# A change to a kernel

A Trainium2 kernel in raw Bass. Each change is traced through the code before it is run; then its result is given, and at the end why.

## The inputs

From the reference program:

~~~python
kernel_name = 'mk_adaln_d1_jaxref_r4_9b2dc8'
~~~

The reference program's inputs, by name, type and shape:

~~~text
L0_attn_x: float32 [4, 512, 512]
L0_attn_ln1_g: float32 [512]
L0_attn_ln1_b: float32 [512]
L0_attn_ln2_g: float32 [512]
L0_attn_ln2_b: float32 [512]
L0_attn_tm_decay: float32 [512]
L0_attn_tm_first: float32 [512]
L0_attn_tm_mk: float32 [1, 1, 512]
L0_attn_tm_mv: float32 [1, 1, 512]
L0_attn_tm_mr: float32 [1, 1, 512]
L0_attn_Wk: float32 [512, 512]
L0_attn_Wv: float32 [512, 512]
L0_attn_Wr: float32 [512, 512]
L0_attn_Wo: float32 [512, 512]
L0_attn_cm_mk: float32 [1, 1, 512]
L0_attn_cm_mr: float32 [1, 1, 512]
L0_attn_Wkey: float32 [2048, 512]
L0_attn_Wval: float32 [512, 2048]
L0_attn_Wcr: float32 [512, 512]
L0_ffn_Wsh_up: float32 [2, 512, 256]
L0_ffn_Wsh_down: float32 [2, 256, 512]
L0_ffn_Wrt_up: float32 [16, 512, 256]
L0_ffn_Wrt_down: float32 [16, 256, 512]
L0_ffn_W_router: float32 [512, 16]
L0_c: float32 [4, 512]
L0_wmod: float32 [512, 3072]
~~~

## The kernel

This version passes the check below. Parts that the changes do not touch are left out, as marked.

~~~python
from contextlib import ExitStack
import concourse.bass as bass
from concourse import mybir
F32 = mybir.dt.float32
F32R = mybir.dt.float32r
BF16 = mybir.dt.bfloat16
I32 = mybir.dt.int32
U16 = mybir.dt.uint16
ALU = mybir.AluOpType
ACT = mybir.ActivationFunctionType
AX = mybir.AxisListType
P = 128
H = 512
KT = H // P
NB = 4
T = 512
TT = T // P
NT = NB * TT
F = 4 * H
MF = F // P
# ... lines 21 to 24 left out
NS = NB * T * 2 // P + NE
FULL = NB * T * 2 // P
NSX = NS + 4
# ... lines 28 to 31 left out
SB = 2
# ... lines 33 to 47 left out
def adaln_block(nc, x_d, c_d, wmod_d, vecs_d, wtm_d, wcm_d, wrt_d, wex_d, out_d):
    top = ExitStack()
    with top:
        def sem(name):
            return top.enter_context(nc.semaphore(name))
        def sbuf(stack, name, shape, dt=F32):
            return stack.enter_context(nc.sbuf_tensor(name, shape, dt))
        def psum(stack, name, shape, dt=F32):
            return stack.enter_context(nc.psum_tensor(name, shape, dt))
# ... lines 57 to 61 left out
        xs_s = nc.dram_tensor("xs_s", (NSX * P, H), F32).ap()
        ys_s = nc.dram_tensor("ys_s", (NSX * P, H), F32).ap()
# ... lines 64 to 86 left out
        wmod = sbuf(overlay, "wmod", [P, 6, KT, H])
# ... lines 88 to 119 left out
        modt = sbuf(overlay, "modt", [NB, 2, H])
# ... lines 121 to 123 left out
        mm_ps = [psum(ps1, f"mm_ps{i}", [P, 512]) for i in range(4)]
# ... lines 125 to 190 left out
        base8 = sbuf(ph3, "base8", [P, SB * TT, H])
# ... lines 192 to 242 left out
        s_wmod = [sem(f"s_wmod{i}") for i in range(6)]
        s_csil = sem("s_csil")
        s_modps = sem("s_modps")
        s_modsb = sem("s_modsb")
        s_modst = sem("s_modst")
        s_stage = [sem("s_stage0"), sem("s_stage1")]
        s_whi = sem("s_whi")
        s_wlo = sem("s_wlo")
# ... lines 251 to 254 left out
        s_nm2 = sem("s_nm2")
        s_nm3 = sem("s_nm3")
        s_h0 = sem("s_h0")
# ... lines 258 to 270 left out
        s_ke = sem("s_ke")
# ... lines 272 to 287 left out
        s_dve = sem("s_dve")
# ... lines 289 to 293 left out
        s_up = sem("s_up")
        s_gelu = sem("s_gelu")
        s_midhi = sem("s_midhi")
        s_midlo = sem("s_midlo")
# ... lines 298 to 316 left out
        s_txhi = sem("s_txhi")
        s_txlo = sem("s_txlo")
# ... lines 319 to 338 left out
        s_silo = sem("s_silo")
# ... lines 340 to 361 left out
        for b in range(NB):
# ... lines 363 to 365 left out
            elif b:
# ... lines 367 to 376 left out
        used_by = {"K": s_kw, "V": s_vm, "R": s_rw, "S": s_sr, "O": s_x2}
# ... lines 378 to 382 left out
        w_of = {"K": wkv_w[:, 0], "V": wkv_w[:, 1], "R": wro_w[:, 0], "O": wro_w[:, 1], "S": wro_w[:, 2]}
        w_load_order = ["K", "V", "R", "O", "S"]
        raw_order = [("K", 0), ("V", 0)]
        for b in range(NB):
# ... lines 387 to 389 left out
            if b + 1 < NB:
                raw_order += [("K", b + 1), ("V", b + 1)]
# ... lines 392 to 411 left out
        def gathered_lower(t):
            return (s_base, 16 * (SB * TT + SOON)) if t < SOON else (s_bsl, 16 * (NT - LATE + NB + NT - SOON))
# ... lines 414 to 419 left out
        def dn_of(t):
            return dn_ps[t % 4] if t < SB * TT else dn5_ps[(t - SB * TT) % 6]
        def ex_free():
            last = (NB - 1) * MF
# ... lines 424 to 427 left out
        def cm_free():
            return [mm_count("K", NB - 1, 3), mm_count("V", NB - 1, 3), mm_count("R", NB - 1, 3),
# ... lines 430 to 457 left out
            if b:
                return xkr[:, n % 2], s_xkr[n % 2], 16 * (n // 2)
            if k < 2:
                return xkr[:, k], s_xkr[k], 16
            return raw[:, k - 2], s_h0r[k - 2], 16 * (NT // 2 + 1)
        def bank_free(eng, s, b, j):
            before = [u for u in order1[:order1.index((s, b, j))] if u[2] == j]
            if before:
                s0, b0, _ = before[-1]
                eng.wait_ge(used_by[s0], b0 * 4 + j + 1)
# ... lines 468 to 476 stand in the diff
                    if b:
                        sp.wait_ge(s_h0st[j], 16 * b)
                        sp.wait_ge(s_hn, hn_count(1, b - 1, j))
                    sp.dma_start(xb[:, j], x_d[t]).then_inc(s_x[j], 16)
            def load_bc(b):
                if b == 1:
                    sp.wait_ge(s_bc, 32)
                    sp.wait_ge(s_modst, 32)
                sp.wait_ge(s_h0, TT * b)
                sp.dma_start(ca_bc[:, :], mod_s[1, b:b + 1, :].partition_broadcast(P)).then_inc(s_bc, 16)
                sp.dma_start(sa_bc[:, :], mod_s[0, b:b + 1, :].partition_broadcast(P)).then_inc(s_bc, 16)
            def load_half(n, src):
                if n >= 2:
                    sp.wait_ge(s_whi, n - 1)
                    sp.wait_ge(s_wlo, n - 1)
                sp.dma_start(stage[:, n % 2], src).then_inc(s_stage[n % 2], 16)
# ... lines 493 to 498 stand in the diff
            sp.dma_start(wrt[:, :, :], wrt_d).then_inc(s_bc, 16)
            for i in row_order[2:]:
                sp.dma_start(wmod[:, i], wmod_d[i]).then_inc(s_wmod[i], 16)
            load_tm(2)
            load_tm(3)
            def store_h0(b, tiles=range(TT)):
                for j in tiles:
                    t = b * TT + j
                    sp.wait_ge(s_h0, t + 1)
                    sp.dma_start(h0_s[t], xb[:, j]).then_inc(s_h0st[j], 16)
# ... lines 509 to 546 left out
            sp.wait_ge(s_ke, 3)
# ... lines 548 to 626 left out
            def store_x4(t):
                sp.wait_ge(s_x4, t + 1)
                rows = out_d[t] if SB * TT <= t < LATE else x4_s[t]
# ... lines 630 to 634 left out
            def load_ht(b):
                for i in range(2):
                    sp.wait_ge(s_h5Tst[i], 32 * (b + 1))
                if b == 0:
                    sp.wait_ge(s_kk, (NB - 1) * MF + 12)
                elif b == 1:
                    sp.wait_ge(s_kvt, TT)
                elif b == 2:
                    sp.wait_ge(s_up, KT)
                else:
                    sp.wait_ge(s_dn, SB * TT)
# ... lines 646 to 653 left out
            def load_unit(u):
                sp.wait_ge(*ex_free()[u])
                sp.dma_start(ex_raw[:, u, 1], wex_d[u]).then_inc(s_wmod[u], 16)
# ... lines 657 to 721 left out
            pairs = sp.value_load(tend[0:1, NE:NE + 1], min_val=NE // 2, max_val=NS // 2)
            with sp.Fori(0, pairs) as i:
                pair(i)
            store_y(pairs * 2, 0, pairs * 2 + 1 + AHEAD)
            sp.wait_ge(s_yst[0], pairs * 16 + 32)
            sp.sem_inc(s_end, 1)
            sp.wait_ge(s_yst[1], pairs * 16 + 16)
            sp.sem_inc(s_end, 1)
            for t in [*range(SB * TT), *range(LATE, NT)]:
                sp.wait_ge(s_o4, t + 1)
                sp.dma_start(out_d[t], g1b[:, t]).then_inc(s_out, 16)
            sp.wait_ge(s_out, 16 * (NB + SB * TT + NT - LATE))
            sp.wait_ge(s_bsl, 16 * (NT - LATE + NB + NT - SOON + LATE - SB * TT))
        @block.tensor
        def _(pe):
            def modulation(i, bank):
                pe.wait_ge(s_wmod[i], 16)
                for k in range(KT):
                    mm = pe.matmul(bank[0:NB, :], cT[:, k, :], wmod[:, i, k, :], start=k == 0, stop=k == KT - 1)
                mm.then_inc(s_modps, 1)
            def first_rows(i):
                pe.wait_ge(s_wmod[i], 16)
                for k in range(KT):
                    mm = pe.matmul(raw_ps[i][:, :], cT[:, k, 0:1].to_broadcast([P, P]), wmod[:, i, k, :],
                                   start=k == 0, stop=k == KT - 1)
                mm.then_inc(s_modps, 1)
            def turn(kind, b, blocks=range(KT)):
                for k in blocks:
# ... lines 750 to 753 left out
                    for j in range(TT):
                        mm = pe.transpose(tp_ps[k % 2][:, j, :], hn[:, j, k * P:(k + 1) * P], ident[:, :])
                    mm.then_inc(s_tp, 1)
            def turn_by_tile(kind, b, blocks):
                for k in blocks:
                    if turned(kind, b, k) > 2:
                        pe.wait_ge(s_hT, turned(kind, b, k) - 2)
                for j in range(TT):
                    pe.wait_ge(s_hn, hn_count(kind, b, j))
                    for k in blocks:
                        mm = pe.transpose(tp_ps[k % 2][:, j, :], hn[:, j, k * P:(k + 1) * P], ident[:, :])
                        if j == TT - 1:
                            mm.then_inc(s_tp, 1)
            def channels_out(s, b, tiles=range(KT)):
                m_ = mix[:, mix_slot(s, b)]
                if b == 0:
                    n = 2 * (w_load_order.index(s) + 1)
                    pe.wait_ge(s_whi, n)
                    pe.wait_ge(s_wlo, n)
                for m in tiles:
                    bank_free(pe, s, b, m)
                    for k in range(KT):
# ... lines 776 to 779 left out
                        mm = mm3(pe, mm_ps[m][:, :], w, [m_[:, i, k, :] for i in range(2)],
                                 k == 0, k == KT - 1)
                    mm.then_inc(s_mm, 1)
            def tokens_out(s, b, tiles=range(TT)):
                if b == 0:
                    n = 2 * (w_load_order.index(s) + 1)
                    pe.wait_ge(s_whi, n)
                    pe.wait_ge(s_wlo, n)
                m_ = rw if s == "O" else mix[:, mix_slot(s, b)]
                for j in tiles:
                    bank_free(pe, s, b, j)
                    for k in range(KT):
                        if j == 0:
                            if s == "O":
                                pe.wait_ge(s_rwhi, b * KT + k + 1)
                                pe.wait_ge(s_rwlo, b * KT + k + 1)
                            else:
                                pe.wait_ge(s_mhi, split_count(s, b, k))
                                pe.wait_ge(s_mlo, split_count(s, b, k))
                        a = [m_[:, i, k, j * P:(j + 1) * P] for i in range(2)]
                        mm = mm3(pe, mm_ps[j][:, :], a, [w_of[s][:, i, k, :] for i in range(2)],
                                 k == 0, k == KT - 1)
                    mm.then_inc(s_mm, 1)
            pe.wait_ge(s_const, 2)
# ... lines 804 to 819 stand in the diff
                else:
                    pe.wait_ge(s_hT, turned(1, 0, KT - 1))
                    modulation(3, tp_ps[0][:, :, :].rearrange("p j c -> p (j c)"))
                channels_out("V", b, [2])
                if b:
                    turn(2, b - 1, [2, 3])
                else:
                    modulation(4, tp_ps[1][:, :, :].rearrange("p j c -> p (j c)"))
                channels_out("V", b, [3])
                channels_out("R", b)
                if b == 0:
# ... lines 831 to 845 left out
            def key(g):
                b, m = divmod(g, MF)
# ... lines 848 to 854 left out
                if b == 0 and m % KT == 0:
                    pe.wait_ge(s_whi, 10 + 2 * (u + 1))
                    pe.wait_ge(s_wlo, 10 + 2 * (u + 1))
                if g >= 2:
                    pe.wait_ge(s_silo, g - 1)
                for k in range(KT):
# ... lines 861 to 864 left out
                    mm = mm3(pe, kk_ps[g % 2][:, :], w, [xk[:, i, k, :] for i in range(2)], k == 0, k == KT - 1)
                mm.then_inc(s_kk, 1)
            def value(g):
                b, m = divmod(g, MF)
                u = 2 * (m // KT) + 1
                if b == 0 and m % KT == 0:
                    pe.wait_ge(s_whi, 10 + 2 * (u + 1))
                    pe.wait_ge(s_wlo, 10 + 2 * (u + 1))
                pe.wait_ge(s_sihi, g + 1)
                pe.wait_ge(s_silo, g + 1)
                if g == 0:
                    pe.wait_ge(s_sr, NT)
                for j in range(TT):
# ... lines 878 to 880 left out
                    mm = mm3(pe, kv_ps[j][:, :], a, [cm_unit(u)[:, i, m % KT, :] for i in range(2)],
                             m == 0, m == MF - 1)
                mm.then_inc(s_kv, 1)
            def last_values():
                pe.wait_ge(s_sihi, NB * MF)
                pe.wait_ge(s_silo, NB * MF)
                for j in range(TT):
                    for g in (NB * MF - 2, NB * MF - 1):
                        m = g % MF
                        a = [silu[:, g % NSILU, i, j * P:(j + 1) * P] for i in range(2)]
                        w = [cm_unit(2 * (m // KT) + 1)[:, i, m % KT, :] for i in range(2)]
                        mm = mm3(pe, kv_ps[j][:, :], a, w, False, m == MF - 1)
                        if j == TT - 1 and m < MF - 1:
                            mm.then_inc(s_kv, 1)
                    mm.then_inc(s_kvt, 1)
            def turn5(t):
# ... lines 897 to 899 left out
                for k in range(KT):
                    mm = pe.transpose(t5_ps[:, k, :], h5_row(t)[:, k * P:(k + 1) * P], ident[:, :])
                mm.then_inc(s_t5, 1)
            def router(t):
                pe.wait_ge(s_h5T, t + 1)
                for k in range(KT):
                    mm = pe.matmul(rt_ps[:, t, :], h5T_of(t)[:, k, :], wrt[:, k, :], start=k == 0, stop=k == KT - 1)
                mm.then_inc(s_rt, 1)
# ... lines 908 to 915 left out
            for g in range(NB * MF):
                b, m = divmod(g, MF)
# ... lines 918 to 929 left out
                if g >= 2 and m:
                    value(g - 2)
                if b:
                    if m == 4:
                        turn5(t + 1)
                    if m == 5:
                        router(t + 1)
                        turn5(t + 3)
                    if m == 6:
                        router(t + 3)
# ... lines 940 to 965 stand in the diff
                    pe.wait_ge(s_wlo, 30)
                for j in tiles:
                    t = b * TT + j
                    if 0 in parts:
                        if t == SB * TT:
                            pe.wait_ge(s_g4, pairs * 2 + 1)
                            pe.wait_ge(s_tmhi, pairs * 2 + 1)
                            pe.wait_ge(s_tmlo, pairs * 2 + 1)
                            pe.wait_ge(s_y4, pairs * 2 + 1 + AHEAD)
                        if t >= SB * TT:
                            if t >= SB * TT + 6:
                                pe.wait_ge(s_gsh, t - 5)
                        elif t >= 4:
# ... lines 979 to 981 left out
                    for k in parts:
                        if j == 0:
                            pe.wait_ge(s_midhi, b * KT + k + 1)
                            pe.wait_ge(s_midlo, b * KT + k + 1)
                        a = [mid_of(b)[:, i, k, j * P:(j + 1) * P] for i in range(2)]
                        w = [ex_w[:, 1, i, k * H:(k + 1) * H] for i in range(2)]
                        mm = mm3(pe, dn_of(t)[:, :], a, w, k == 0, k == KT - 1)
                    if KT - 1 in parts:
                        mm.then_inc(s_dn, 1)
            def table_row():
                pe.wait_ge(s_col, 1)
                for i in range(2):
                    mm = pe.matmul(tab_ps[:, i], cols[0:NSX, i:i + 1], ident[0:NSX, 0:NSX], start=True, stop=True)
                mm.then_inc(s_tabps, 1)
            last = NT - TT
            first, rest, every = range(KT - 1), [KT - 1], range(KT)
            shared_up(0, [0, 1])
            turn5(last)
            shared_up(0, [2])
            router(last)
            turn5(last + 1)
            shared_up(0, [3])
            router(last + 1)
            turn5(last + 2)
            shared_down(0, [0], [0, 1])
            router(last + 2)
            turn5(last + 3)
            shared_down(0, [0], [2, 3])
            router(last + 3)
            shared_down(0, [1], every)
            shared_down(0, [2], [0, 1])
# ... lines 1013 to 1021 stand in the diff
            def turn_x(par, xs_count):
                pe.wait_ge(s_xs[par], xs_count)
                for k in range(KT):
                    mm = pe.transpose(xs_ps[par][:, k, :], xsb[:, par, k * P:(k + 1) * P], ident[:, :])
                mm.then_inc(s_tx, 1)
            def word_of(q):
                return nc.values_load(tab[0:1, 0, bass.ds(q, 1)], engines=[mybir.EngineType.PE], min_val=0,
                                      max_val=8 * NE - 1,
                                      skip_runtime_bounds_check_because="a word is 9 e + BASE - ERING (e // ERING), e under NE")
            def slot_of(word):
                return nc.s_assert_within(
                    word & 7, 0, RING - 1, skip_runtime_bounds_check_because="the low bits are (.. mod RING)")
            def up(word, r, par, count):
                pe.wait_ge(s_exr, word)
                pe.wait_ge(s_txlo, count)
                for k in range(KT):
# ... lines 1038 to 1040 left out
                    mm = mm3(pe, up4_ps[par][:, 0:H // 2], a, w, k == 0, k == KT - 1)
                mm.then_inc(s_u4, 1)
            def turn_m(par, count):
                pe.wait_ge(s_g4, count)
                for k in range(2):
                    mm = pe.transpose(tm_ps[:, k, :], mb[:, par, k * P:(k + 1) * P], ident[:, :])
                mm.then_inc(s_tm, 1)
            def down(r, par, count, free_count):
                pe.wait_ge(s_tmlo, count)
                pe.wait_ge(s_y4, free_count)
                for k in range(2):
# ... lines 1052 to 1054 left out
                    mm = mm3(pe, dn4_ps[par][:, :], a, w, k == 0, k == 1)
                mm.then_inc(s_d4, 1)
# ... lines 1057 to 1061 left out
            pairs = pe.value_load(tend[0:1, NE:NE + 1], min_val=NE // 2, max_val=NS // 2)
# ... lines 1063 to 1065 left out
            pe.wait_ge(s_gsh, SB * TT - 2)
            up(w0, slot_of(w0), 0, 1)
            shared_down(1, [3], rest)
            pe.wait_ge(s_gsh, SB * TT - 1)
# ... lines 1070 to 1073 left out
                down(slot_of(w0), 0, i * 2 + 1, i * 2 + 1)
                w2 = word_of(i * 2 + 2)
                turn_m(1, i * 2 + 2)
                up(w2, slot_of(w2), 0, i * 2 + 3)
                turn_x(1, i * 16 + 32)
                down(slot_of(w1), 1, i * 2 + 2, i * 2 + 2)
                w3 = word_of(i * 2 + 3)
                turn_m(0, i * 2 + 3)
                return w2, w3
            with pe.Fori(0, pairs) as i:
                held = [pe.snap(kept[k], min_val=0, max_val=8 * NE - 1) for k in range(2)]
# ... lines 1085 to 1093 stand in the diff
        @block.vector
        def _(dve):
            own = Count(s_dve)
            def done(ins):
                dve.wait_ge(s_dve, own.up(ins))
            dve.memset(hT[:, :, 0:1], 0.0).then_inc(s_const, 1)
            dve.wait_ge(s_csil, 1)
            dve.tensor_tensor(cT[:, :, :], cT[:, :, :], sgc[:, :, :], ALU.mult).then_inc(s_csil, 1)
            def aggregated(st, mv, s_out, j0=0, j1=TT):
                for j in range(j0, j1):
                    ins = dve.bn_aggr(mv[:, j], st[:, j])
# ... lines 1105 to 1123 left out
            def first_norm_c(b):
# ... lines 1125 to 1129 left out
                for j in range(TT):
                    dve.scalar_tensor_tensor(out=xb[:, j], in0=xb[:, j], scalar=rs1[:, j:j + 1], in1=shift[:, :],
                                             op0=ALU.mult, op1=ALU.add).then_inc(s_h0, 1)
            def first_norm_d(b):
                if b:
                    dve.wait_ge(s_rs2, b)
                for j in range(TT):
                    dve.wait_ge(s_h0, b * TT + j + 1)
# ... lines 1138 to 1140 left out
            def centred(kind, b):
                mv, rs, nm, s_r, s_out = ((mv2, rs2, nm2, s_rs2, s_nm2) if kind == 1 else
# ... lines 1143 to 1149 left out
            def differences(kind, b, blocks=range(KT)):
                for k in blocks:
# ... lines 1152 to 1154 left out
            def mixed(s, b, k):
                vec = {"K": V_MK, "V": V_MV, "R": V_MR, "X": V_CK, "S": V_CR}[s]
# ... lines 1157 to 1175 left out
            def v_out(b, m):
                n = b * KT + m + 1
                dve.wait_ge(s_e2, n)
                dve.wait_ge(s_mm, mm_count("V", b, m))
                dve.tensor_tensor(eT[:, m, :], mm_ps[m][:, :], eT[:, m, :], ALU.mult).then_inc(s_vm, 1)
# ... lines 1181 to 1185 left out
            def r_out(b, m):
# ... lines 1187 to 1189 left out
                dve.tensor_tensor(eT[:, m, :], mm_ps[m][:, :], eT[:, m, :], ALU.mult).then_inc(s_rw, 1)
# ... lines 1191 to 1194 left out
            def o_out(b, j):
# ... lines 1196 to 1203 left out
                dve.tensor_tensor(x2b[:, j], mm_ps[j][:, :], h0r[:, t % 2], ALU.add).then_inc(s_x2, 1)
            def o_stats(b, j):
# ... lines 1206 to 1212 left out
                elif j == TT - 1:
# ... lines 1214 to 1223 left out
            def gate_floor(i):
                src = modr[:, i]
                dve.wait_ge(s_modsb, row_count(i))
                done(dve.tensor_scalar(modt[:, 0], src, 0.0, 2.0, ALU.is_ge, ALU.mult))
                done(dve.tensor_scalar(modt[:, 1], src, -1.0, 0.25, ALU.mult, ALU.max))
                done(dve.tensor_tensor(modt[:, 1], src, modt[:, 1], ALU.max))
                dve.scalar_tensor_tensor(out=src, in0=modt[:, 0], scalar=-1.0, in1=modt[:, 1],
                                         op0=ALU.add, op1=ALU.mult).then_inc(s_ke, 1)
            first_norm_a(0)
            first_norm_b(0)
            first_norm_c(0)
            first_norm_d(0)
# ... lines 1236 to 1242 stand in the diff
            differences(1, 0, [2])
            mixed_lo("K", 0, 0)
            mixed("K", 0, 2)
            differences(1, 0, [3])
            mixed_lo("K", 0, 1)
            mixed("K", 0, 3)
            mixed_lo("K", 0, 2)
            mixed("V", 0, 0)
            mixed_lo("K", 0, 3)
            for k in range(1, KT):
                mixed("V", 0, k)
                mixed_lo("V", 0, k - 1)
            mixed_lo("V", 0, 3)
            for b in range(NB):
# ... lines 1257 to 1298 left out
                    mixed("X", b - 1, 1)
                    mixed_lo("S", b - 1, 3)
                    r_out(b, 1)
                    rw_lo(b, 0)
                    mixed("X", b - 1, 2)
                    mixed("X", b - 1, 3)
                    r_out(b, 2)
                    rw_lo(b, 1)
                    r_out(b, 3)
                    rw_lo(b, 2)
                    rw_lo(b, 3)
# ... lines 1310 to 1315 stand in the diff
                    rw_lo(b, 1)
                    r_out(b, 3)
                    rw_lo(b, 2)
                    rw_lo(b, 3)
                if more:
                    differences(1, b + 1)
                    mixed("K", b + 1, 0)
                    mixed("K", b + 1, 1)
                    mixed_lo("K", b + 1, 0)
                    mixed("K", b + 1, 2)
                    mixed_lo("K", b + 1, 1)
                    mixed("K", b + 1, 3)
                    mixed_lo("K", b + 1, 2)
                    mixed("V", b + 1, 0)
                    mixed_lo("K", b + 1, 3)
                    o_out(b, 0)
                    mixed("V", b + 1, 1)
                    mixed_lo("V", b + 1, 0)
                    o_stats(b, 0)
                    o_out(b, 1)
                    mixed("V", b + 1, 2)
                    mixed_lo("V", b + 1, 1)
                    o_stats(b, 1)
                    o_out(b, 2)
                    mixed("V", b + 1, 3)
                    mixed_lo("V", b + 1, 2)
                    o_stats(b, 2)
                    mixed_lo("V", b + 1, 3)
# ... lines 1344 to 1370 left out
            def silu_lo(g):
                dve.wait_ge(s_sihi, g + 1)
                dve.tensor_tensor(silu[:, g % NSILU, 1, :], kk_ps[g % 2][:, :], silu[:, g % NSILU, 0, :].bitcast(F32),
                                  ALU.subtract).then_inc(s_silo, 1)
            def post_a(t):
                if t < NT - TT:
                    dve.wait_ge(s_kv, (t // TT + 1) * MF)
# ... lines 1378 to 1385 left out
            def post_c(t):
# ... lines 1387 to 1393 left out
                if t < TT:
                    dve.wait_ge(s_wlo, 26)
# ... lines 1396 to 1475 left out
            for g in range(NB * MF):
                b, m = divmod(g, MF)
                t = (b - 1) * TT
                if m == MF - 1 and b + 1 < NB:
                    xk_lo(b + 1, [0, 1])
                silu_lo(g)
                if m == MF - 1 and b + 1 < NB:
# ... lines 1483 to 1515 left out
            def mid_lo(n):
                b, m = divmod(n, KT)
                dve.wait_ge(s_midhi, n + 1)
                dve.tensor_tensor(mid_of(b)[:, 1, m, :], up_ps[n % 2][:, :], mid_of(b)[:, 0, m, :].bitcast(F32),
                                  ALU.subtract).then_inc(s_midlo, 1)
            def gb_shared(t):
                dve.wait_ge(s_dn, t + 1)
                dve.wait_ge(s_gb, 16 * (t // TT + 1))
                if t < TT:
                    dve.wait_ge(s_x4st[t], 16 * NB)
                if t == TT:
                    dve.wait_ge(s_rt, NT)
                    for i in range(2):
                        dve.wait_ge(s_h5Tst[i], 16 * NT // 2)
                dve.tensor_tensor(base8[:, t], dn_ps[t % 4][:, :], gb_bc[:, :], ALU.mult).then_inc(s_gsh, 1)
# ... lines 1531 to 1599 left out
            def table_d():
                dve.wait_ge(s_tabps, 1)
                dve.tensor_copy(tab[:, :, :], tab_ps[:, :, :]).then_inc(s_tab, 1)
# ... lines 1603 to 1610 left out
            mid_lo(0)
# ... lines 1612 to 1615 left out
            mid_lo(1)
            post_a(t + 3)
            post_b(t + 3)
            post_d(t + 2)
            post_c(t + 3)
            mid_lo(2)
            post_d(t + 3)
            mid_lo(3)
            ht_lo(1, [0, 1])
            route(NB - 1)
            gb_shared(0)
            ht_lo(1, [2])
            place_a(NB - 1)
            place_b(NB - 1)
# ... lines 1630 to 1649 stand in the diff
                dve.wait_ge(s_txhi, count)
                dve.tensor_tensor(xsT[:, par, 1], xs_ps[par][:, :, :], xsT[:, par, 0].bitcast(F32), ALU.subtract)\
                    .then_inc(s_txlo, 1)
            def turned_mid_lo(par, count):
                dve.wait_ge(s_tmhi, count)
                dve.tensor_tensor(mbT[:, par, 1], tm_ps[:, 0:2, :], mbT[:, par, 0].bitcast(F32), ALU.subtract)\
                    .then_inc(s_tmlo, 1)
            def y_out(par, count, stored):
                dve.wait_ge(s_d4, count)
                if stored is not None:
                    dve.wait_ge(s_yst[par], stored)
# ... lines 1661 to 1665 left out
            gb_shared(TT + 3)
            dve.wait_ge(s_gsh, SB * TT)
            dve.sem_inc(s_y4, AHEAD)
            turned_mid_lo(0, 1)
            pairs = dve.value_load(tend[0:1, NE:NE + 1], min_val=NE // 2, max_val=NS // 2)
# ... lines 1671 to 1677 left out
            with dve.Fori(0, pairs) as i:
                pair(i)
            y_out(0, pairs * 2 + 1, pairs * 16 + 16)
# ... lines 1681 to 1693 left out
            def based(t):
                if t == 0:
                    dve.wait_ge(s_base, 16 * SB * TT)
                base = base8[:, t] if t < SB * TT else bsb[:, t - LATE]
                dve.tensor_tensor(g1b[:, t], g1b[:, t], base, ALU.add).then_inc(s_o4, 1)
            def combine(tiles, middle=()):
# ... lines 1700 to 1702 left out
                for n in middle:
                    mid_lo(n)
                if tiles[0] >= SB * TT:
# ... lines 1706 to 1708 left out
                for t in tiles:
                    if t >= SB * TT:
# ... lines 1711 to 1713 left out
                    if SB * TT <= t < LATE:
# ... lines 1715 to 1722 left out
            mid_lo(8)
            mid_lo(9)
            combine([0])
            mid_lo(10)
            ht_lo(3, [0, 1])
            mid_lo(11)
# ... lines 1729 to 1732 left out
            mid_lo(12)
            combine([7])
            mid_lo(13)
            combine([8, 9], middle=[14])
            mid_lo(15)
# ... lines 1738 to 1741 left out
        def _(act):
            act.wait_ge(s_small, 16)
            act.activation(sgc[:, :, :], cT[:, :, :], ACT.Sigmoid).then_inc(s_csil, 1)
            def weight_hi(n):
                if n >= 26:
                    act.wait_ge(s_wmod[(n - 26) // 2], 32)
                    act.activation(ex_part(n, 0), ex_part(n, 1, ex_raw), ACT.Copy).then_inc(s_whi, 1)
# ... lines 1749 to 1758 left out
                act.activation(w[:, 0, k0:k0 + KT // 2, :], stage[:, n % 2].rearrange("p (k c) -> p k c", c=H),
                               ACT.Copy).then_inc(s_whi, 1)
            def hn_out(kind, b, tiles=range(TT)):
                src, rs, nm, s_nm = (xb, rs2, nm2, s_nm2) if kind == 1 else (x2b, rs3, nm3, s_nm3)
# ... lines 1763 to 1769 left out
            def to_hT(kind, b, blocks=range(KT)):
                g, o = (V_G1, V_B1) if kind == 1 else (V_G2, V_B2)
                for k in blocks:
# ... lines 1773 to 1777 left out
            def mixed_hi(s, b, tiles=range(KT)):
                i = split_order.index((s, b))
                for k in tiles:
                    act.wait_ge(s_raw, split_count(s, b, k))
                    if i >= 2 and k == 0:
                        act.wait_ge(s_mm, mm_count(*split_order[i - 2], 3))
                    act.activation(mix[:, i % 2, 0, k, :], raw_at(s, b, k), ACT.Copy)\
                        .then_inc(s_mhi, 1)
            def w_out(b, tiles):
                for m in tiles:
                    act.wait_ge(s_mm, mm_count("K", b, m))
                    if b:
                        act.wait_ge(s_rwlo, (b - 1) * KT + m + 1)
                    act.activation(eT[:, m, :], mm_ps[m][:, :], ACT.Relu, scale=-1.0,
# ... lines 1792 to 1802 left out
            def sigmoids(b, tiles):
                for m in tiles:
                    act.wait_ge(s_mm, mm_count("R", b, m))
                    act.activation(mm_ps[m][:, :], mm_ps[m][:, :], ACT.Sigmoid).then_inc(s_sig, 1)
# ... lines 1807 to 1811 left out
            def sr_out(b, tiles=range(TT)):
                for j in tiles:
# ... lines 1814 to 1817 left out
                    else:
                        act.wait_ge(s_ke, 3)
                    act.activation(srb[:, t % 2], mm_ps[j][:, :], ACT.Sigmoid).then_inc(s_sr, 1)
            def rows_out(i, bank):
                act.wait_ge(s_modps, rows_summed(i))
                if i in (1, 4):
                    ins = act.activation(modr[:, i], bank[0:NB, :], ACT.Identity, bias=1.0)
                else:
                    ins = act.activation(modr[:, i], bank[0:NB, :], ACT.Copy)
                ins.then_inc(s_modsb, 1)
            groups = [(xs_s, q) for q in range(0, NSX, 4)] + [(ys_s, q) for q in range(NSX - 4, -1, -4)]
            def clear_slots(i):
                if i == 0:
                    act.wait_ge(s_con, 1)
                rows_s, q = groups[i]
                act.dma_start(rows_s[q * P:(q + 4) * P, :].rearrange("(p r) h -> p (r h)", p=P)
                              .rearrange("p (k c) -> p k c", c=P),
                              zero[:, :].rearrange("p (k c) -> p k c", k=1).to_broadcast([P, 4 * KT, P]))\
                    .then_inc(s_zero, 16)
            act.wait_ge(s_modps, 1)
# ... lines 1838 to 1853 stand in the diff
            for b in range(NB):
                more = b + 1 < NB
                w_out(b, [0, 1])
                exps(b, [0])
                if b:
                    hn_out(2, b - 1, [0, 1])
                w_out(b, [2])
                exps(b, [1])
                if b:
                    hn_out(2, b - 1, [2, 3])
                w_out(b, [3])
                if more:
                    clear_slots(6 * b + 0)
                mixed_hi("R", b, [0, 1])
                if b == 0:
                    rows_out(3, tp_ps[0][:, :, :].rearrange("p j c -> p (j c)"))
                mixed_hi("R", b, [2])
                exps(b, [2])
                mixed_hi("R", b, [3])
                if more:
                    clear_slots(6 * b + 1)
# ... lines 1875 to 1877 left out
                if more:
                    clear_slots(6 * b + 2)
                if b == 0:
                    rows_out(4, tp_ps[1][:, :, :].rearrange("p j c -> p (j c)"))
                    weight_hi(6)
                    weight_hi(7)
                if b:
                    to_hT(2, b - 1, [2, 3])
                    mixed_hi("S", b - 1, [0, 1])
# ... lines 1887 to 1889 left out
                if b:
                    mixed_hi("S", b - 1, [2])
                if more:
                    hn_out(1, b + 1, [2, 3])
                if b:
                    mixed_hi("S", b - 1, [3])
                sigmoids(b, [1])
                if more:
                    clear_slots(6 * b + 3)
# ... lines 1899 to 1906 left out
                if more:
                    clear_slots(6 * b + 4)
# ... lines 1909 to 1914 left out
                if more:
                    mixed_hi("K", b + 1)
# ... lines 1917 to 1921 left out
                if more:
                    clear_slots(6 * b + 5)
                if more:
                    mixed_hi("V", b + 1)
# ... lines 1926 to 1934 left out
            mixed_hi("S", NB - 1, [0])
            to_hT(2, NB - 1, [2])
            mixed_hi("S", NB - 1, [1])
            to_hT(2, NB - 1, [3])
            mixed_hi("S", NB - 1, [2, 3])
            weight_hi(12)
            weight_hi(13)
            def xk_hi(b, tiles=range(KT)):
                for k in tiles:
# ... lines 1944 to 1946 left out
                    if b:
                        act.wait_ge(s_kk, b * MF)
# ... lines 1949 to 1956 left out
            def to_h5T(t):
# ... lines 1958 to 1960 left out
                elif t >= 2:
# ... lines 1962 to 1967 left out
                    act.wait_ge(s_end, 2)
                for k in tiles:
                    act.activation(ht_of(b)[:, 0, k, :], ht_of(b)[:, 1, k, :].bitcast(F32), ACT.Copy)\
                        .then_inc(s_hthi, 1)
            act.wait_ge(s_xraw, NB * KT)
            xk_hi(0)
            sr_out(NB - 1)
            for g in range(NB * MF):
                b, m = divmod(g, MF)
                if m == MF - 1 and b + 1 < NB:
                    xk_hi(b + 1, [0, 1])
# ... lines 1979 to 1986 stand in the diff
                if m == MF - 1 and b + 1 < NB:
                    xk_hi(b + 1, [2, 3])
                if b == NB - 1 and m in (9, 10, 11, 12):
                    weight_hi(26 + 2 * (m - 9))
                    weight_hi(27 + 2 * (m - 9))
                if b == NB - 1 and m == 13:
                    ht_hi(0)
                if b == NB - 1 and m == 15:
                    weight_hi(34)
                    weight_hi(35)
            def gelu(b, tiles=range(KT)):
                for m in tiles:
                    n = b * KT + m
                    act.wait_ge(s_up, n + 1)
                    act.activation(up_ps[n % 2][:, :], up_ps[n % 2][:, :], ACT.Gelu).then_inc(s_gelu, 1)
                    act.wait_ge(s_gelu, n + 1)
                    if b == 0 and m == 0:
                        act.wait_ge(s_kk, NB * MF)
                    if b == 1 and m == 0:
                        act.wait_ge(s_kvt, TT)
                    if 2 <= b < SB:
                        act.wait_ge(s_dn, (b - 1) * TT)
                    act.activation(mid_of(b)[:, 0, m, :], up_ps[n % 2][:, :], ACT.Copy).then_inc(s_midhi, 1)
            last = NT - TT
            gelu(0, [0])
            weight_hi(36)
            gelu(0, [1])
            to_h5T(last)
            weight_hi(37)
            gelu(0, [2])
            to_h5T(last + 1)
            gelu(0, [3])
            to_h5T(last + 2)
            ht_hi(1, [0, 1])
# ... lines 2021 to 2029 stand in the diff
            def gelu4(par, count):
                act.wait_ge(s_u4, count)
                act.activation(mb[:, par], up4_ps[par][:, 0:H // 2], ACT.Gelu).then_inc(s_g4, 1)
            def turned_mid_hi(par, count):
                act.wait_ge(s_tm, count)
                act.activation(mbT[:, par, 0], tm_ps[:, 0:2, :], ACT.Copy).then_inc(s_tmhi, 1)
            turned_hi(0, 1)
            turned_hi(1, 2)
            gelu4(0, 1)
            turned_mid_hi(0, 1)
            act.wait_ge(s_tab, 1)
            pairs = act.value_load(tend[0:1, NE:NE + 1], min_val=NE // 2, max_val=NS // 2)
            with act.Fori(0, pairs) as i:
# ... lines 2043 to 2053 left out
            gelu(2, [0, 1])
            scaled([0])
            ht_hi(3, [0, 1])
            gelu(2, [2])
            ht_hi(3, [2, 3])
            scaled([1])
            gelu(2, [3])
            scaled([2, 3, 4, 5, 6, 7, 8, 9])
            gelu(3, [0])
            gelu(3, [1])
            gelu(3, [2])
            scaled([10, 11])
            gelu(3, [3])
            scaled([12, 13, 14, 15])
        @block.gpsimd
        def _(pool):
# ... lines 2070 to 2093 left out
            def weight_lo(n):
                if n >= 26:
                    pool.wait_ge(s_whi, n + 1)
                    pool.tensor_tensor(ex_part(n, 1), ex_part(n, 1, ex_raw), ex_part(n, 0).bitcast(F32),
                                       ALU.subtract).then_inc(s_wlo, 1)
                    return
                w = w_of[w_load_order[n // 2]] if n < 10 else cm_unit((n - 10) // 2)
                k0 = (n % 2) * KT // 2
                pool.wait_ge(s_whi, n + 1)
                pool.tensor_tensor(w[:, 1, k0:k0 + KT // 2, :], stage[:, n % 2].rearrange("p (k c) -> p k c", c=H),
                                   w[:, 0, k0:k0 + KT // 2, :].bitcast(F32), ALU.subtract).then_inc(s_wlo, 1)
            def rsqrt(rs, mv, b, s_in, s_out, kind, j0=0, j1=TT):
                pool.wait_ge(s_in, b + 1 + (j0 > 0))
                if b and kind:
                    pool.wait_ge(s_hn, hn_count(kind, b - 1, TT - 1))
                pool.tensor_tensor(rs[:, j0:j1].rearrange("p (t a) -> p t a", a=1), mv[:, j0:j1, 1:2],
# ... lines 2110 to 2117 stand in the diff
            for b in range(NB):
                if b + 1 < NB:
                    rsqrt(rs1, mv1, b + 1, s_st1, s_rs1, 0)
                    rsqrt(rs2, mv2, b + 1, s_st2, s_rs2, 1)
                for n in {0: (6, 7, 8, 9), NB - 1: (10, 11)}.get(b, ()):
                    weight_lo(n)
                if b < NB - 1:
                    rsqrt(rs3, mv3, b, s_st3, s_rs3, 2)
            rsqrt(rs3, mv3, NB - 1, s_st3, s_rs3, 2, 0, TT - 1)
            rsqrt(rs3, mv3, NB - 1, s_st3, s_rs3, 2, TT - 1, TT)
            pool.wait_ge(s_xraw, NB * KT)
# ... lines 2129 to 2146 left out
            def post_rsqrt(t):
                pool.wait_ge(s_st5, t + 1)
                if t >= 2:
                    pool.wait_ge(s_h5, t - 1)
                pool.tensor_tensor(rs5[:, t % 2:t % 2 + 1], mv5[:, t % 2, 1:2], neghalf[:, :], ALU.pow)\
                    .then_inc(s_rs5, 1)
# ... lines 2153 to 2156 left out
            for b in range(NB):
                if b:
                    for j in range(TT):
                        post_rsqrt((b - 1) * TT + j)
# ... lines 2161 to 2169 left out
                    pool.memset(ntile[:, :, 0:1], 0.0).then_inc(s_con, 1)
                    pool.memset(used[:, 0:1], 0.0).then_inc(s_con, 1)
                    pool.memset(now[:, :], 0.0).then_inc(s_con, 1)
            def ht_lo(b, tiles=range(KT)):
                if b:
                    pool.wait_ge(s_htlo, b * KT)
                for k in tiles:
                    n = b * KT + k
                    pool.wait_ge(s_hthi, n + 1)
                    pool.tensor_tensor(ht[:, 1, k, :], ht[:, 1, k, :].bitcast(F32), ht[:, 0, k, :].bitcast(F32),
                                       ALU.subtract).then_inc(s_htlo, 1)
# ... lines 2181 to 2190 stand in the diff
            def expert_done(e):
                end = pool.value_load(tend[0:1, e:e + 1], min_val=1, max_val=NS)
                pool.wait_ge(s_d4, end)
            def raw_of(e):
                return ex_raw[:, ring_slot(e), 1] if ring_slot(e) < BASE + PRE else raw6[:, 1]
            def expert_load(e):
                if e < ERING:
                    pool.wait_ge(s_up, SB * KT)
                else:
                    expert_done(e - ERING)
                    pool.tensor_tensor(thr[:, e:e + 1], zero[:, 0:1], zero[:, 1:2], ALU.add)
# ... lines 2202 to 2215 left out
            pool.wait_ge(s_wlo, 38)
# ... lines 2217 to 2249 left out
            pool.wait_ge(s_base, 16 * SB * TT)
# ... lines 2251 to 2262 left out
            pool.wait_ge(s_up, (NB - 1) * KT + 1)
            for t in range(NG, NT):
                gather_upper(t)
            for t in range(SB * TT, LATE):
# ... lines 2267 to 2269 left out
def kernel(**inputs):
# ... lines 2271 to 2280 left out
    wmod = np.stack([tiled(g["wmod"][:, i * 512:(i + 1) * 512]).reshape(128, 4, 512) for i in range(6)])
# ... lines 2282 to 2291 left out
    ins = {"x": x, "c": c, "wmod": wmod, "vecs": vecs, "wtm": wtm, "wcm": wcm,
# ... lines 2293 to 2303 left out
~~~

## The check

Each version is built for the chip and then run in the instruction-level simulator with its race detector on. The run must end, and the outputs must be finite and agree with the reference within bounds. A version can fail by a data race, a semaphore race, a deadlock, NaN or inf, wrong values, a read of memory that it has not written, or a refusal by the build. The simulator fills memory that was never written with NaN and refuses most reads of bytes that still belong to an earlier tile.

## Change 1, to the kernel above

~~~diff
--- before.py
+++ after.py
@@ -468,9 +468,7 @@
         @block.sync
         def _(sp):
             sp.dma_start(cT[:, :, :], c_d).then_inc(s_small, 16)
-            for i in (1, 0):
-                sp.dma_start(wmod[:, i], wmod_d[i]).then_inc(s_wmod[i], 16)
-            nx = [0]
+            sp.dma_start(wmod[:, 1], wmod_d[1]).then_inc(s_wmod[1], 16)
             def load_x(b, tiles=range(TT)):
                 for j in tiles:
                     t = b * TT + j
@@ -493,6 +491,7 @@
             def load_tm(n):
                 load_half(n, wtm_d[n // 2, :, (n % 2) * HALF:(n % 2 + 1) * HALF])
             load_x(0)
+            sp.dma_start(wmod[:, 0], wmod_d[0]).then_inc(s_wmod[0], 16)
             load_tm(0)
             load_tm(1)
             sp.dma_start(vecs[:, :, :], vecs_d).then_inc(s_bc, 16)
@@ -804,16 +803,18 @@
             pe.wait_ge(s_csil, 2)
             first_rows(1)
             first_rows(0)
-            for i in range(3):
+            for i in range(2):
                 modulation(i, mm_ps[i])
-            modulation(5, mm_ps[3])
             turn_by_tile(1, 0, [0, 1])
             turn(1, 0, [2, 3])
+            modulation(2, mm_ps[2])
             for b in range(NB):
                 for m in range(KT):
                     if b == 0:
                         pe.wait_ge(s_modsb, m + 2)
                     channels_out("K", b, [m])
+                    if b == 0 and m == 0:
+                        modulation(5, mm_ps[3])
                 channels_out("V", b, [0, 1])
                 if b:
                     turn(2, b - 1, [0, 1])
@@ -940,26 +941,28 @@
                     if m == 8:
                         prefix_sums(b - 1)
             last_values()
-            def shared_up(b, tiles=range(KT)):
+            def shared_up(b, tiles=range(KT), blocks=range(KT)):
                 for m in tiles:
                     n = b * KT + m
-                    if n >= 2:
-                        pe.wait_ge(s_midlo, n - 1)
-                    else:
-                        pe.wait_ge(s_silo, NB * MF)
-                    if m == 0 and b == SB:
-                        pe.wait_ge(s_txhi, pairs * 2 + 2)
-                        pe.wait_ge(s_txlo, pairs * 2 + 2)
-                    if n == 0:
-                        pe.wait_ge(s_whi, 28)
-                        pe.wait_ge(s_wlo, 28)
-                    for k in range(KT):
+                    if 0 in blocks:
+                        if n >= 2:
+                            pe.wait_ge(s_midlo, n - 1)
+                        else:
+                            pe.wait_ge(s_silo, NB * MF)
+                        if m == 0 and b == SB:
+                            pe.wait_ge(s_txhi, pairs * 2 + 2)
+                            pe.wait_ge(s_txlo, pairs * 2 + 2)
+                        if n == 0:
+                            pe.wait_ge(s_whi, 28)
+                            pe.wait_ge(s_wlo, 28)
+                    for k in blocks:
                         if m == 0:
                             pe.wait_ge(s_hthi, b * KT + k + 1)
                             pe.wait_ge(s_htlo, b * KT + k + 1)
                         w = [ex_w[:, 0, i, k * H + m * P:k * H + (m + 1) * P] for i in range(2)]
                         mm = mm3(pe, up_ps[n % 2][:, :], w, [ht_of(b)[:, i, k, :] for i in range(2)], k == 0, k == KT - 1)
-                    mm.then_inc(s_up, 1)
+                    if KT - 1 in blocks:
+                        mm.then_inc(s_up, 1)
             def shared_down(b, tiles, parts):
                 if b == 0 and 0 in tiles:
                     pe.wait_ge(s_whi, 30)
@@ -1013,9 +1016,9 @@
             prefix_sums(NB - 1)
             shared_down(0, [2], [2, 3])
             shared_down(0, [3], every)
-            shared_up(1, [0, 1])
+            shared_up(1, [0, 1, 2])
             table_row()
-            shared_up(1, [2, 3])
+            shared_up(1, [3])
             shared_down(1, [0], every)
             shared_down(1, [1, 2], every)
             pe.wait_ge(s_tab, 1)
@@ -1085,9 +1088,11 @@
                 w2, w3 = pair(i, *held)
                 nc.reg_mov(kept[0], w2)
                 nc.reg_mov(kept[1], w3)
+            shared_up(SB, [0], range(2))
             down(slot_of(pe.snap(kept[0], min_val=0, max_val=8 * NE - 1)), 0, pairs * 2 + 1, pairs * 2 + 1)
+            shared_up(SB, [0], range(2, KT))
             for b in range(SB, NB):
-                shared_up(b)
+                shared_up(b, range(b == SB, KT))
                 shared_down(b, [0, 1], range(KT - 1))
                 shared_down(b, [0, 1], rest)
                 shared_down(b, [2, 3], every)
@@ -1236,7 +1241,6 @@
             centred(1, 0)
             dve.wait_ge(s_bc, 32)
             dve.tensor_scalar(floor[:, :], vecs[:, V_FIRST, :], -1.0, PP0, ALU.mult, ALU.add).then_inc(s_ke, 1)
-            gate_floor(2)
             differences(1, 0, [0, 1])
             mixed("K", 0, 0)
             mixed("K", 0, 1)
@@ -1310,6 +1314,8 @@
                 else:
                     r_out(b, 0)
                     r_out(b, 1)
+                    gate_floor(2)
+                    dve.wait_ge(s_ke, 2)
                     gate_floor(5)
                     rw_lo(b, 0)
                     r_out(b, 2)
@@ -1630,20 +1636,20 @@
             ht_lo(1, [3])
             gates_a()
             table_a()
+            mid_lo(4)
             table_b()
             table_c()
+            mid_lo(5)
             gb_shared(1)
-            mid_lo(4)
             gb_shared(2)
-            mid_lo(5)
+            table_d()
+            mid_lo(6)
             gb_shared(3)
-            mid_lo(6)
             mid_lo(7)
-            table_d()
+            gb_shared(TT)
             gates_b()
             by_expert()
             last_tiles()
-            gb_shared(TT)
             gb_shared(TT + 1)
             gb_shared(TT + 2)
             def turned_lo(par, count):
@@ -1838,16 +1844,19 @@
             act.activation(ca_bc[:, :], raw_ps[1][:, :], ACT.Identity, bias=1.0).then_inc(s_modsb, 1)
             weight_hi(0)
             weight_hi(1)
-            for i in range(3):
+            for i in range(2):
                 rows_out(i, mm_ps[i])
             hn_out(1, 0)
-            rows_out(5, mm_ps[3])
             act.wait_ge(s_bc, 32)
             to_hT(1, 0)
-            mixed_hi("K", 0)
+            mixed_hi("K", 0, [0, 1])
+            rows_out(2, mm_ps[2])
+            mixed_hi("K", 0, [2, 3])
             weight_hi(2)
             weight_hi(3)
-            mixed_hi("V", 0)
+            mixed_hi("V", 0, [0, 1])
+            rows_out(5, mm_ps[3])
+            mixed_hi("V", 0, [2, 3])
             weight_hi(4)
             weight_hi(5)
             act.wait_ge(s_ke, 1)
@@ -1979,8 +1988,10 @@
                 silu_hi(g)
                 if 14 + g < 26:
                     weight_hi(14 + g)
-                elif 18 + g - 12 < len(groups):
+                elif g < 14:
                     clear_slots(18 + g - 12)
+                elif 17 <= g < 23:
+                    clear_slots(20 + g - 17)
                 if b and m in (4, 5):
                     to_h5T((b - 1) * TT + 2 * (m - 4))
                     to_h5T((b - 1) * TT + 2 * (m - 4) + 1)
@@ -2021,9 +2032,9 @@
             to_h5T(last + 3)
             ht_hi(1, [2, 3])
             ht_hi(2)
+            gelu(1)
             act.wait_ge(s_sub, 1)
             act.activation(pr[:, :, :], pr[:, :, :], ACT.Exp).then_inc(s_exp, 1)
-            gelu(1)
             def turned_hi(par, count):
                 act.wait_ge(s_tx, count)
                 act.activation(xsT[:, par, 0], xs_ps[par][:, :, :], ACT.Copy).then_inc(s_txhi, 1)
@@ -2110,8 +2121,10 @@
                                    neghalf[:, :].rearrange("p (t a) -> p t a", a=1).to_broadcast([P, j1 - j0, 1]),
                                    ALU.pow).then_inc(s_out, 1)
             rsqrt(rs1, mv1, 0, s_st1, s_rs1, 0)
+            pool.wait_ge(s_h0, TT)
             weight_lo(0)
             rsqrt(rs2, mv2, 0, s_st2, s_rs2, 1)
+            pool.wait_ge(s_nm2, 1)
             weight_lo(1)
             for n in range(2, 6):
                 weight_lo(n)
@@ -2181,10 +2194,10 @@
             for n in range(26, 34):
                 weight_lo(n)
             ht_lo(0)
+            for t in range(NT - TT, NT):
+                post_rsqrt(t)
             weight_lo(34)
             weight_lo(35)
-            for t in range(NT - TT, NT):
-                post_rsqrt(t)
             scatters(NB - 1)
             weight_lo(36)
             weight_lo(37)
~~~

### Trace

1. Hunks in order.
- SP: `wmod[:, 0]` load moves behind `load_x(0)`; `nx = [0]` is removed.
- PE: `modulation(2, mm_ps[2])` moves behind the transposes; `modulation(5, mm_ps[3])` moves behind `channels_out("K", 0, [0])`. Touches `s_modps`, `s_modsb`, `mm_ps[2]`, `mm_ps[3]`.
- PE: `shared_up` gains `blocks`; `table_row()` follows tile 2 of batch 1; tile 0 of batch SB is split around the last `down`.
- DVE: `gate_floor(2)` moves into the b == 0 branch, followed by `wait_ge(s_ke, 2)` and `gate_floor(5)`; `mid_lo(4..6)`, `table_d`, `gb_shared(TT)` are reordered.
- ACT: `rows_out(2)` and `rows_out(5)` move between the `mixed_hi` calls; `clear_slots` 20.. move to g = 17..22; `gelu(1)` moves before the Exp.
- Pool: waits on `s_h0`, `s_nm2` are added; `post_rsqrt` moves before `weight_lo(34)`.

2. Counts of `s_modps` and `s_modsb`. PE increments `s_modps` in the order first_rows 1, first_rows 0, rows 0, 1, 2, 5, 3, 4, before and after the change: values 1 to 8. ACT increments `s_modsb` with `ca_bc` (1), then rows 0 (2), 1 (3), 2 (4), 5 (5). The order is kept, so `rows_summed` and `row_count` (bodies left out) keep their meaning.

3. The K loop on PE for b == 0, with `pe.wait_ge(s_modsb, m + 2)` as the guard that `rows_out` has read `mm_ps[m]`.
- m = 0: needs 2, row 0 read; K0 writes `mm_ps[0]`. Then `modulation(5, mm_ps[3])`, `s_modps` = 6.
- m = 1: needs 3, row 1 read.
- m = 2: needs 4, `rows_out(2, mm_ps[2])`.
- m = 3: needs 5, `rows_out(5, mm_ps[3])`.
Each bank is overwritten only after its read. `mm_ps[3]` has no earlier user when row 5 is written, and `bank_free` has an empty `before` list for K, b = 0. The banks are guarded.

4. Can these waits be met? `modulation(2)` follows `turn(1, 0, [2, 3])` and waits only on `s_wmod[2]`. ACT runs `mixed_hi("K", 0, [0, 1])`, then `rows_out(2)`, which needs `s_modps` = 5; PE reaches that without any `s_mhi`. K0 needs the four `s_mhi` blocks; ACT gives blocks 2, 3 after `rows_out(2)`, and DVE supplies `s_raw` from `mixed("K", 0, ..)`, which no longer stands behind `gate_floor(2)`. No cycle here.

5. `rows_out(5)` comes after `weight_hi(2)`, `weight_hi(3)` and `mixed_hi("V", 0, [0, 1])`. Does any of them need K3?
- `weight_hi(2)` needs stage half 2: `load_half(2)` waits `s_whi` >= 1, `s_wlo` >= 1.
- `weight_hi(3)` needs `s_wlo` >= 2.
- `mixed_hi` waits on `s_mm` only for `i >= 2`; `raw_order` starts K, V, which puts V at index 1 if `split_order` (left out) follows it. The old order also placed `mixed_hi("V", 0)` without a new dependence.
- `s_raw` for V blocks 0, 1: DVE issues `mixed("V", 0, 0)`, `mixed_lo("K", 0, 3)`, `mixed("V", 0, 1)`; these need `s_mhi` of K3, given earlier on ACT. The wait for the raw slot is in left-out lines of `mixed`.
`rows_out(5)` needs `s_modps` = 6, given after K0. The printed lines resolve.

6. New Pool waits. `s_h0` >= 4 comes from `first_norm_c(0)`, which needs `s_rs1`, issued by Pool just before. `s_nm2` >= 1 comes from `centred(1, 0)`, after `rsqrt(rs2, ...)`. Neither depends on `s_wlo`. `s_h0` reaches 4 only by four DVE increments; `s_nm2` reaches 1 by one. SP: `load_tm(2)` blocks on `s_wlo` >= 1, hence on `s_h0` = 4; x, `wmod[1]`, `wmod[0]` are all issued ahead of it, and `row_order[2:]` too. `store_h0` comes later and is not a precondition of `s_h0` for b = 0. Both waits are met.

7. `gate_floor` and `s_ke`. Values: `floor` gives 1, `gate_floor(2)` gives 2, `gate_floor(5)` gives 3, unchanged. `gate_floor(5)` writes `modt[:, 0]` right after the last instruction of `gate_floor(2)` reads `modt[:, 0]` and `modt[:, 1]` without `done`. The new `dve.wait_ge(s_ke, 2)` waits for that instruction's completion, which closes the write-after-read. `gate_floor(2)` waits `row_count(2)`, long met. Printed consumers wait for 1 (ACT) and 3 (SP, `sr_out`). A consumer of value 2 in left-out lines cannot be checked; `modr[:, 2]` is complete at 3 in any case.

8. `shared_up` split. n = 8, bank `up_ps[0]`: blocks 0, 1 carry the waits `s_midlo` >= 7, `s_txhi`, `s_txlo` >= pairs*2+2; `start` only at k == 0; the increment only with k = 3. Between the halves `down` writes `dn4_ps[0]` with a start. The Trainium skill, PSUM, states that a first matmul clears written-bits over its own bank only. Is `dn4_ps[0]` the bank of `up_ps[0]`? The allocation is left out; the guards on `s_txhi`, `s_txlo` are those of the readers of `xs_ps`, not `s_y4`, which points to `xs_ps` as the alias. Cycle check: `s_txhi` pairs*2+2 needs `turn_x(1, ...)` of the last trip, issued inside the loop. `s_hthi`, `s_htlo` 9, 10 come from `ht_hi(2)` and its low part; the position of `ht_lo(2)` is left out. `range(b == SB, KT)` gives 1..3 for b = 2 and 0..3 for b = 3, so `s_up` still totals 16.

9. Batch 1 on PE, ACT, DVE. n = 6 waits `s_midlo` >= 5 (`mid_lo(4)`), n = 7 waits 6 (`mid_lo(5)`). DVE: `mid_lo(4)` follows `table_a`; `mid_lo(5)` follows `table_c`; `table_d` waits `s_tabps`, from `table_row`, which follows n = 6 and needs `s_col`, given before `table_d`. `mid_lo(6)` needs `s_up` = 7, issued before `table_row`; `mid_lo(7)` needs n = 7, after `table_row`. Then `gb_shared(4)` needs `s_dn` = 5; that `shared_down` waits `s_midlo` 5..8 and, for t >= 4, a left-out wait after `gb_shared(0)`. All precede. `gelu(1)` now finishes before `s_sub`; the Exp consumer must stand after `mid_lo(7)`. `gates_b()` does; bodies of `gates_a` and `table_a..c` are left out. `gb_shared(TT)` waits `s_rt` = 16 and `s_h5Tst`, none produced by `gates_b` in printed lines.

10. `clear_slots`. Indices 0..17 in phase 1; g = 12, 13 give 18, 19; g = 17..22 give 20..25, total 26. `groups` has, with NSX = 36 + NE, 26 entries for NE = 16 (NSX = 52, 13 + 13). NE is left out; NE = 16 fits the bound. Entries 0..12 clear `xs_s` early; the delayed ones clear `ys_s`, written in the expert phase. The `s_zero` waits are left out; the final total is unchanged.

11. Pool reorder: `post_rsqrt(12..15)` needs `s_st5`, `s_h5` from DVE. PE's `shared_up(0)` needs `s_wlo` >= 28 only, `post_c` 26. `weight_lo(34)` waits `s_whi` 35, given at m = 15. No printed wait on `s_wlo` 35 or 36 lies before those norms. `nx` has no printed use.

12. Weighing. No printed line yields a fault. The riskiest new accesses are `modulation(5, mm_ps[3])`, closed by `pe.wait_ge(s_modsb, m + 2)` at m = 3, and the reuse of `modt`, closed by `dve.wait_ge(s_ke, 2)`. Remaining risk lies in left-out lines: a deadlock through `s_exp`, `ht_lo(2)` or `mixed`, then a race on PSUM aliases. The forecast is a pass.

Verdict before the run: it passes the check (chance of passing: 66 in 100).

### Result

The version passed the check. It also gave the right result on a Trainium2 chip.

## Why change 1 passed

A near version failed with a data race:

~~~text
RaceCondition: Single-core race (core 0)
WRITE(modt) without proper synchronization with prior op READ(modt) which is DVE instruction #99, but this WRITE is only synchronized with DVE instructions through #98.
Prior Instruction I-5397 : DVE TensorScalarPtr wait:S[s_dve]>=43 out=[dt.float32@modr_set+1024:[[3072, 4], [1, 512]]] in=[dt.float32@modt_set:[[1024, 4], [1, 512]], -1, dt.float32@modt_set+512:[[1024, 4], [1, 512]]] op0=AluOpType.add reverse0=False op1=AluOpType.mult reverse1=False apply_transpose=False is_tensor_scalar_addr=False is_scalar_tensor_tensor=True is_tensor_tensor_scan=False negate_second_output=False  update:S[s_ke]++1
[cut]
~~~

From that version to this one:

~~~diff
--- before.py
+++ after.py
@@ -1316,4 +1316,5 @@
                     r_out(b, 1)
                     gate_floor(2)
+                    dve.wait_ge(s_ke, 2)
                     gate_floor(5)
                     rw_lo(b, 0)
~~~

The most fragile place is the new pairing of `gate_floor(2)` and `gate_floor(5)` back to back on DVE. Both use `modt` as scratch. The first three instructions of `gate_floor` are wrapped in `done(...)`, which waits on `s_dve`; the last, `dve.scalar_tensor_tensor(out=src, in0=modt[:, 0], ..., in1=modt[:, 1], ...)`, only increments `s_ke`. The next call opens with a `tensor_scalar` that writes `modt[:, 0]`, preceded only by a wait on `s_modsb`, an ACT count.

The message names that last instruction: I-5397 reads `modt_set` and `modt_set+512`, writes `modr_set+1024` (row 2 times 512) and updates `s_ke`. The write was synchronized through #98, the last `done`, not #99. The writer is cut off; in the printed code the next write to `modt` after #99 is the `modt[:, 0]` write that opens `gate_floor(5)`, and the one added line stands just ahead of it.

The deciding rule comes from the message: a write on DVE must wait for completion of an earlier DVE read of the same bytes; queue order is not counted. The Trainium skill, VectorE: DVE Perf Modes, measures only same-engine read-after-write; no chip run of the near version is shown.

`dve.wait_ge(s_ke, 2)` closes it: `floor` gives 1, #99 gives 2. Before the change, `differences` and `mixed` calls stood between the two, and since that version passed, some wait between them covered the last read of `modt`; their waits are left out.

The trace in hindsight. The forecast was right. Step 7 decided it: it named the reuse of `modt` and the closing line `dve.wait_ge(s_ke, 2)`, the one line the near version lacks. One claim in step 9 is false as a requirement: the Exp consumer need not stand after `mid_lo(7)`. The last tile of `gelu(1)` waits for `s_up` = 8, which needs `s_midlo` >= 6 and `table_row`, so a place after `mid_lo(5)` and after the producer of `s_col` is enough. 

Among the steps that rested on left-out lines or a guess: 2 (`rows_summed`, `row_count`), 5 (`split_order`, waits in `mixed`), 8 (`xs_ps` guessed as the alias of `up_ps[0]`; place of `ht_lo(2)`), 9 (consumer of `s_exp`), 10 (NE = 16 inferred), 11 (`nx` unused).

The result settles the doubts over a deadlock through `s_exp`, `ht_lo(2)` or `mixed`, a bank clash between `up_ps[0]` and `dn4_ps[0]`, and the `groups` bound. It does not show which tensor aliases `up_ps[0]`.

To carry over. When a reorder puts two calls of a DVE helper that share a scratch buffer next to each other, check whether the helper's last reader of that scratch is waited on before the next call's first write. If it signals another semaphore than the engine's own counter, count that semaphore's value and look for a wait on it.
